# A change to a kernel

A Trainium2 kernel in Tile. Each change is traced through the code before it is run; then its result is given, and at the end why.

## The inputs

The reference program's inputs, by name, type and shape:

~~~text
x: float32 [8, 256, 512]
ctx_2048: float32 [8, 256, 512]
mask_1x1xSxS2_fc1: float32 [1, 1, 256, 256]
mask_Bx1xSxS2_ff1: float32 [8, 1, 256, 256]
L0_xattn_w_q: float32 [512, 512]
L0_xattn_w_k: float32 [512, 512]
L0_xattn_w_v: float32 [512, 512]
L0_xattn_w_o: float32 [512, 512]
L0_xattn_alpha: float32 []
L1_xattn_Wqkv0: float32 [3072, 256]
L1_xattn_Wqkv1: float32 [3072, 256]
L1_xattn_Winj0: float32 [3072, 256]
L1_xattn_Winj1: float32 [3072, 256]
L1_xattn_Wo: float32 [256, 1024]
L1_xattn_bo: float32 [256]
L1_xattn_r_w_bias: float32 [16, 64]
L2_xattn_ln1_s: float32 [512]
L2_xattn_ln1_b: float32 [512]
L2_xattn_w_qkv: float32 [512, 1536]
L2_xattn_b_qkv: float32 [1536]
L2_xattn_w_ao: float32 [512, 512]
L2_xattn_b_ao: float32 [512]
L2_xattn_ln2_s: float32 [512]
L2_xattn_ln2_b: float32 [512]
L2_xattn_w_q: float32 [512, 512]
L2_xattn_b_q: float32 [512]
L2_xattn_w_kv: float32 [512, 1024]
L2_xattn_b_kv: float32 [1024]
L2_xattn_w_co: float32 [512, 512]
L2_xattn_b_co: float32 [512]
L2_xattn_ln3_s: float32 [512]
L2_xattn_ln3_b: float32 [512]
L2_xattn_w1: float32 [512, 2048]
L2_xattn_b1: float32 [2048]
L2_xattn_w2: float32 [2048, 512]
L2_xattn_b2: float32 [512]
L3_xattn_ln1_w: float32 [512]
L3_xattn_ln1_b: float32 [512]
L3_xattn_ln2_w: float32 [512]
L3_xattn_ln2_b: float32 [512]
L3_xattn_maa_x: float32 [512]
L3_xattn_maa_w1: float32 [512, 160]
L3_xattn_maa_w2: float32 [5, 32, 512]
L3_xattn_maa_stack: float32 [1, 5, 512]
L3_xattn_time_decay: float32 [512]
L3_xattn_td_w1: float32 [512, 64]
L3_xattn_td_w2: float32 [64, 512]
L3_xattn_u: float32 [32, 16, 1]
L3_xattn_Wr: float32 [512, 512]
L3_xattn_Wk: float32 [512, 512]
L3_xattn_Wv: float32 [512, 512]
L3_xattn_Wg: float32 [512, 512]
L3_xattn_Wo: float32 [512, 512]
L3_xattn_gn_w: float32 [512]
L3_xattn_gn_b: float32 [512]
L3_xattn_ffn_maa_k: float32 [512]
L3_xattn_ffn_maa_r: float32 [512]
L3_xattn_Wfk: float32 [512, 512]
L3_xattn_Wfr: float32 [512, 512]
L3_xattn_Wfv: float32 [512, 512]
~~~

## The kernel

This version passes the check below. Parts that the changes do not touch are left out, as marked.

~~~python
import math
from contextlib import ExitStack
from itertools import chain
import numpy as _np
import concourse.bass as bass
import concourse.tile as tile
from concourse import mybir
from concourse._compat import with_exitstack
from concourse.masks import make_identity
F32 = mybir.dt.float32
F32R = mybir.dt.float32r
AF = mybir.ActivationFunctionType
# ... lines 13 to 18 left out
H = 512
class K:
# ... lines 21 to 23 left out
    def hi(self, eng, dst, src):
        nc = self.nc
        if eng == "a":
            nc.scalar.copy(dst, src)
# ... lines 28 to 44 left out
def layer0(k, B, ident, xn, xT, cT, wq, wk, wv, woT, alpha, zout):
    tc, nc = k.tc, k.nc
    scale = 1.0 / math.sqrt(H)
    with ExitStack() as ctx:
# ... lines 49 to 54 left out
        with tc.tile_pool(name="l0s", bufs=2, reuse_waits="tile") as sp:
            for (a, b, dh, dl) in ((wk, wq, MTh, MTl), (wv, woT, WVh, WVl)):
                hl = []
                for nm, src in (("a", a), ("b", b)):
# ... lines 59 to 64 left out
                    hl.append((h_, l_))
# ... lines 66 to 132 left out
def layer1(k, B, ident, z, u, w, woT, bo, rwb, zout):
    tc, nc = k.tc, k.nc
    NP = 8
    NU = (B // 2) * NP
    ET = mybir.EngineType
    with ExitStack() as ctx:
# ... lines 139 to 142 left out
        rb = cp.tile([P, NP], F32, name="rb"); nc.sync.dma_start(rb, rwb)
# ... lines 144 to 149 left out
        with tc.tile_pool(name="l1zz", bufs=1, reuse_waits="tile") as zzp:
            zz = zzp.tile([64, 512], F32, name="zz")
            nc.vector.memset(zz, 0.0)
            for i in range(2):
                for bb in range(2):
                    for h in range(2):
                        r = 64 + 2 * bb + h
                        nc.scalar.copy(X2s[i][64:128, bb, h], zz)
# ... lines 158 to 170 left out
        U, A, posts = {}, {}, []
# ... lines 172 to 176 left out
        def acts(bp, q):
            d = A[bp]
            f, c = d["f", q], q % 2
            h_ = zp.tile([P, 2, 512], F32R, tag=f"{q}h", name="zh")
            l_ = zp.tile([P, 2, 512], F32R, tag=f"{q}l", name="zl")
            k.split(h_, l_, f)
            d[q] = h_, l_
            if q == 0:
                d["acc"] = ap_.tile([P, 2, 2, 512], F32, tag="acc", name="acc")
            if q < 2:
                nc.gpsimd.tensor_scalar(d["acc"][:, c], f, 1.0, bot[:, c:c + 1], ALU.mult, ALU.add)
        def weights(un, t, eng="pp"):
            wf = wp.tile([P, 2, 2, 2, P], F32, tag="wf", name="wf")
            nc.sync.dma_start(wf, w[un % NP, :, t])
            wh = wp.tile([P, 2, 2, 2, P], F32R, tag="wh", name="wh", bufs=3)
            wl = wp.tile([P, 2, 2, 2, P], F32R, tag="wl", name="wl", bufs=3)
            for i in range(2):
                k.split(wh[:, i], wl[:, i], wf[:, i], *eng)
            U.setdefault(un, {})["w", t] = wh, wl
        def gemm(un, t, i, part):
            d, a = U[un], A[un // NP]
            hs = slice(i * SH, i * SH + SH)
            if part == 0:
                d["g"] = pg.tile([P, 2, SH], F32, tag="g", name="g")
            ps = d["g"]
            wh, wl = d["w", t]
            for q in (2 * part, 2 * part + 1):
                ah, al = (x[:, :, hs] for x in a[q])
                lh, ll = (x[:, i, q // 2, q % 2] for x in (wh, wl))
                nc.tensor.matmul(ps, lh, ah, start=(q == 0), stop=False)
                nc.tensor.matmul(ps, lh, al, start=False, stop=False)
                nc.tensor.matmul(ps, ll, ah, start=False, stop=(q == 3))
            if part == 0:
                return
            if i == 0:
                if t == 0:
                    d["X1"], d["X2"] = xp.tile([P, 2, 2, 512], F32R, tag="X1", name="X1"), X2s[un % 2]
                elif t == 1:
                    d["K1"], d["K2"] = xp.tile([P, 2, 2, 512], F32R, tag="K1", name="K1"), K2s[un % 2]
                else:
                    d["VT"] = vp.tile([P, 2, 512], F32, tag="VT", name="VT", bufs=1)
            bias = lambda h: rb[h * 64:h * 64 + 64, un % NP:un % NP + 1]
            def act():
                if t == 2:
                    nc.scalar.copy(d["VT"][:, :, hs], ps)
                for h in range(2 if t < 2 else 0):
                    src = ps[h * 64:h * 64 + 64]
                    if t == 0:
                        nc.scalar.activation(d["X1"][0:64, :, h, hs], src, AF.Identity, bias=bias(h))
                    else:
                        nc.scalar.copy(d["K1"][0:64, :, h, hs], src)
            def rest():
                for h in range(2):
                    src = ps[h * 64:h * 64 + 64]
                    if t == 0:
                        nc.vector.scalar_tensor_tensor(d["X1"][64:128, :, h, hs], src, bias(h), d["X1"][0:64, :, h, hs].bitcast(F32), ALU.add, ALU.subtract)
                    else:
                        nc.vector.tensor_tensor(d["K2"][0:64, :, h, hs], src, d["K1"][0:64, :, h, hs].bitcast(F32), ALU.subtract)
                if i == 1:
                    a_, b_ = (d["X2"][0:64], d["X1"][0:64]) if t == 0 else (d["K1"][64:128], d["K1"][0:64])
                    for bb in range(2):
                        k.hi("p", a_[:, bb], b_[:, bb].bitcast(F32))
            posts.append((act, rest if t < 2 else None))
        def turn_v(un, bb):
            d = U[un]
            ps = pg.tile([P, 4, P], F32, tag="g", name="g")
            for j in range(4):
                nc.tensor.transpose(ps[:, j], d["VT"][:, bb, j * P:j * P + P], ident)
            v = d["V", bb] = vp.tile([P, 4, P], F32, tag="V", name="V")
            posts.append((lambda: nc.scalar.copy(v, ps), None))
        def row_max(un, m):
            d = U[un]
            bb, h, it = m // 2 % 2, m % 2, m // 4
            if m == 0:
                d["mc"] = sm.tile([P, 4, 4], F32, name="mc")
            ps = p_s.tile([P, 512], F32, tag="s", name="s")
            nc.tensor.matmul(ps, d["X1"][:, bb, h, it * P:it * P + P], d["K1"][:, bb, h], start=True, stop=True)
            nc.vector.tensor_reduce(d["mc"][:, it, 2 * bb + h:2 * bb + h + 1], ps, AX.X, ALU.max)
        def max_rows(un):
            d = U[un]
# ... lines 257 to 267 stand in the diff
            js = slice(j * P, j * P + P)
            if h == 0:
                d["P", s // 2] = ppl.tile([P, 2, 512], F32, tag="P", name="Pt")
            ps = p_t.tile([P, 512], F32, tag="t", name="t")
            nc.tensor.matmul(ps, d["K1"][:, bb, h, js], d["X1"][:, bb, h], start=True, stop=False)
            nc.tensor.matmul(ps, d["K2"][:, bb, h, js], d["X2"][:, bb, h], start=False, stop=True)
            nc.scalar.activation(d["P", s // 2][:, h], ps, AF.Exp, scale=0.125)
        def pv(un, g):
            d = U[un]
            bb, j = divmod(g, 4)
            if j == 0:
                d["pav"] = p_a.tile([P, 512], F32, tag="av", name="pav")
            pav, Pt = d["pav"], d["P", g]
            for h in range(2):
                nc.tensor.matmul(pav[h * 64:h * 64 + 64], d["V", bb][:, j, h * 64:h * 64 + 64], Pt[:, h], start=(j == 0), stop=(j == 3))
            if j == 1:
                d["Q", bb] = ppl.tile([P, 2, 512], F32, tag="Q", name="Q", bufs=2)
                nc.vector.tensor_tensor(d["Q", bb], d["P", g - 1], Pt, ALU.add)
            elif j > 1:
                nc.vector.tensor_tensor(d["Q", bb], d["Q", bb], Pt, ALU.add)
            if j == 3:
                av = d["av", bb] = ap_.tile([P, 512], F32, tag="av", name="av", bufs=3)
                posts.append((lambda: nc.scalar.copy(av, pav), None))
        def wo_split(un):
            wof = wp.tile([P, SH], F32, tag="wof", name="wof", bufs=1)
            nc.sync.dma_start(wof, woT[:, un % NP])
            wo = U[un]["wo"] = [wp.tile([P, SH], F32R, tag=n, name=n) for n in ("woh", "wol")]
            k.split(*wo, wof, "p", "p")
        def sums(un):
            d = U[un]
            ps = pg.tile([P, 512], F32, tag="g", name="psum")
            for i in range(4):
                nc.tensor.matmul(ps[32 * i:32 * i + 32], ones[:, :32], d["Q", i // 2][:, i % 2], start=True, stop=True, tile_position=(0, 32 * i))
            def spread():
                ss = ap_.tile([P, 512], F32, tag="av", name="ss", bufs=3)
                nc.scalar.copy(ss, ps)
                d1 = dp.tile([4, 512], F32, tag="d1", name="d1")
                for i in range(4):
                    nc.sync.dma_start(d1[i:i + 1], ss[32 * i:32 * i + 1])
                rr = sm.tile([P, 16], F32, tag="rr", name="rr")
                nc.sync.dma_start(rr, d1.rearrange("r (q c) -> (r q) c", c=16))
                d["rr"] = rr
            posts.append((spread, None))
        def sums2(un):
            d = U[un]
            r2 = sm.tile([P, 16], F32, tag="r2", name="r2")
            nc.vector.reciprocal(r2, d["rr"])
            d2 = dp.tile([4, 512], F32, tag="d2", name="d2")
            nc.sync.dma_start(d2.rearrange("r (q c) -> (r q) c", c=16), r2)
            for bb in range(2):
                r_ = d["r", bb] = ap_.tile([P, 512], F32, tag="rb", name="rb_")
                for h in range(2):
                    nc.sync.dma_start(r_[64 * h:64 * h + 64], d2[2 * bb + h:2 * bb + h + 1].broadcast_to((64, 512)))
        def sums_now(un, bb):
            d = U[un]
            ps = p_s.tile([P, 8], F32, tag="s", name="sc")
            for h in range(2):
                for it in range(4):
                    nc.tensor.matmul(ps[:, 4 * h + it:4 * h + it + 1], d["Q", bb][:, h, it * P:it * P + P], ones[:, 0:1], start=True, stop=True)
            r = sm.tile([P, 8], F32, tag="r2", name="r2")
            nc.vector.reciprocal(r, ps)
            D = ppl.tile([P, 2, 512], F32, tag="P", name="D")
            for h in range(2):
                for it in range(4):
                    nc.vector.tensor_scalar(D[:, h, it * P:it * P + P], ident, r[:, 4 * h + it:4 * h + it + 1], None, ALU.mult)
            pr = d["r", bb] = p_t.tile([P, 512], F32, tag="t", name="pr")
            for h in range(2):
                nc.tensor.matmul(pr[64 * h:64 * h + 64], ones[:, :64], D[:, h], start=True, stop=True)
        def heads(un, bb, eng="pp"):
            d = U[un]
            an = d["av", bb]
            nc.vector.tensor_tensor(an, an, d["r", bb], ALU.mult)
            d["a", bb] = [ap_.tile([P, 512], F32R, tag=n, name=n, bufs=1) for n in ("ah", "al")]
            k.split(*d["a", bb], an, *eng)
        def outproj(un, bb, ot):
            d = U[un]
            acc = A[un // NP]["acc"]
            po = pg.tile([P, 512], F32, tag="g", name="po")
            os_ = slice(ot * P, ot * P + P)
            k.mm3(po, [(d["wo"][0][:, os_], d["wo"][1][:, os_], *d["a", bb])])
            posts.append((lambda: nc.vector.tensor_tensor(acc[:, ot, bb], acc[:, ot, bb], po, ALU.add), None))
        def centre(bp, bb):
            d = A[bp]
            acc = d["acc"]
            ps = pg.tile([P, 512], F32, tag="g", name="mu")
            for ot in range(2):
                nc.tensor.matmul(ps, mean, acc[:, ot, bb], start=(ot == 0), stop=(ot == 1))
            s = d["sq", bb] = ppl.tile([P, 2, 512], F32, tag="P", name="sq")
            def post():
                for ot in range(2):
                    x = acc[:, ot, bb]
                    nc.vector.tensor_tensor(x, x, ps, ALU.subtract)
                    nc.scalar.activation(s[:, ot], x, AF.Square)
            posts.append((None, post))
        def variance(bp, bb):
            d = A[bp]
            ps = pg.tile([P, 4], F32, tag="g", name="va")
            for it in range(4):
                for ot in range(2):
                    nc.tensor.matmul(ps[:, it:it + 1], d["sq", bb][:, ot, it * P:it * P + P], mean[:, 0:1], start=(ot == 0), stop=(ot == 1))
            if bb == 0:
                d["va"] = sm.tile([P, 8], F32, tag="va", name="va", bufs=1)
            posts.append((None, lambda: nc.vector.tensor_copy(d["va"][:, 4 * bb:4 * bb + 4], ps)))
        def deviation(bp):
            va = A[bp]["va"]
            nc.scalar.activation(va, va, AF.Sqrt, bias=k.eps)
            nc.vector.reciprocal(va, va)
        def normed(bp, bb):
            d = A[bp]
            D = ppl.tile([P, 2, 4, P], F32, tag="P", name="D")[:, 0]
            for it in range(4):
                nc.vector.tensor_scalar(D[:, it], ident, d["va"][:, 4 * bb + it:4 * bb + it + 1], None, ALU.mult)
            ps = pg.tile([P, 4, P], F32, tag="g", name="rs")
            nc.tensor.matmul(ps, ones, D, start=True, stop=True)
            def post():
                for ot in range(2):
                    x = d["acc"][:, ot, bb]
                    nc.vector.tensor_tensor(x, x, ps.rearrange("p q c -> p (q c)"), ALU.mult)
                nc.scalar.dma_start(zout[2 * bp + bb].rearrange("(t p) l -> p t l", p=P), d["acc"][:, :, bb])
            posts.append((None, post))
        E(tc.manual_schedule(engines={ET.PE, ET.DVE, ET.Pool, ET.Activation}))
        for q in range(4):
            raw(0, q)
            acts(0, q)
        for t in (1, 0, 2):
            weights(0, t, "ap" if t == 2 else "av")
        for un in range(-1, NU + 1):
            cur, nxt, prv = 0 <= un < NU, un + 1 < NU, un >= 1
            end, last = un == NU, un == NU - 1
            bp = (un - 2) // NP
            done = un >= 2 and (un - 2) % NP == NP - 1 and not end
            for s in range(16):
                todo, posts = posts, []
# ... lines 401 to 428 stand in the diff
                        wo_split(un - 1)
                    if s == 6:
                        sums2(un - 1)
                    if s in (9, 12):
# ... lines 433 to 440 stand in the diff
                    if s in (5, 8):
                        variance(bp, s // 8)
                    if s == 10:
                        deviation(bp)
                    if s in (11, 13):
                        normed(bp, s // 13)
                if un + 2 < NU:
                    if s in (4, 8, 14):
                        weights(un + 2, {4: 1, 8: 0, 14: 2}[s])
                    if (un + 2) % NP == 0:
                        b1 = (un + 2) // NP
                        if s in (5, 6):
                            raw(b1, s - 5)
                        if s >= 13:
# ... lines 455 to 462 stand in the diff
                    if s == 10:
                        sums_now(un, 0)
                if end:
                    bp = NU // NP - 1
                    if s == 0:
                        heads(un - 1, 0, "av")
                        outproj(un - 1, 0, 0)
                        outproj(un - 1, 0, 1)
                    if s == 1:
                        sums_now(un - 1, 1)
                        heads(un - 1, 1, "av")
                        centre(bp, 0)
                    if s == 2:
                        outproj(un - 1, 1, 0)
                        outproj(un - 1, 1, 1)
                    if s == 3:
                        variance(bp, 0)
                        centre(bp, 1)
                    if s == 4:
                        variance(bp, 1)
                    if s == 5:
                        deviation(bp)
                        normed(bp, 0)
                        normed(bp, 1)
def ln_rows(k, pool, dst, src, n):
    nc = k.nc
    mv = pool.tile([P, n, 2], F32, tag="mv", name="mv")
    for i in range(n):
        st = pool.tile([P, 6], F32, tag="st", name="st")
        nc.vector.bn_stats(st, src[i])
        nc.vector.bn_aggr(mv[:, i], st)
    sd = pool.tile([P, n], F32, tag="sd", name="sd")
    nc.scalar.activation(sd, mv[:, :, 1], AF.Sqrt, bias=k.eps)
    rd = pool.tile([P, n], F32, tag="rd", name="rd")
    nc.vector.reciprocal(rd, sd)
    for i in range(n):
        nc.vector.tensor_scalar(dst[i], src[i], mv[:, i, 0:1], rd[:, i:i + 1], ALU.subtract, ALU.mult)
def attention(k, B, ident, xin, xout, wq, wk, wv, wo, bq, bk, bv, bo, lns, lnb, mask, kvT):
    tc, nc = k.tc, k.nc
    HD = 32
    scale = 1.0 / math.sqrt(HD)
    self_kv = kvT is None
    NB = B // 2
    with ExitStack() as ctx:
        E = ctx.enter_context
        cp = E(tc.tile_pool(name="atc", bufs=1, reuse_waits="tile"))
        xp = E(tc.tile_pool(name="atx", bufs=2, reuse_waits="tile"))
        qp = E(tc.tile_pool(name="atq", bufs=2, reuse_waits="tile"))
        sp = E(tc.tile_pool(name="atp", bufs=4, reuse_waits="tile"))
        sm = E(tc.tile_pool(name="atm", bufs=4, reuse_waits="tile"))
        pg = E(tc.tile_pool(name="atg", bufs=2, space=PSUM, reuse_waits="tile"))
        p_s = E(tc.tile_pool(name="ats", bufs=2, space=PSUM, reuse_waits="tile"))
        p_a = E(tc.tile_pool(name="ata", bufs=1, space=PSUM, reuse_waits="tile"))
        S, masks = {}, {}
        def load_in(bp):
            d = S[bp] = {}
            xi = d["xi"] = xp.tile([P, 4, H], F32, tag="xi", name="xi", bufs=1)
            for bb in range(2):
                nc.sync.dma_start(xi[:, 2 * bb:2 * bb + 2], xin[2 * bp + bb].rearrange("(t p) e -> p t e", p=P))
        def get_mask(b):
            key = b if mask.shape[0] > 1 else 0
            if key not in masks:
                n = 2 if mask.shape[0] > 1 else 1
                m = xp.tile([P, 2, SH], F32, tag="mk", name="mk", bufs=n)
                nc.sync.dma_start(m, mask[key].rearrange("(t p) j -> p t j", p=P))
                c = xp.tile([P, 2, SH], F32, tag="mc", name="mc", bufs=n)
                nc.gpsimd.tensor_scalar(c, m, 1.0, 10000.0, ALU.subtract, ALU.mult)
                masks[key] = (m, c)
            return masks[key]
        load_in(0)
        def col(nm, a):
            t = cp.tile([P, 4], F32, name=nm)
            nc.sync.dma_start(t, a)
            return t
        s_, b_, q_, k_, v_ = col("lns", lns), col("lnb", lnb), col("bq", bq), col("bk", bk), col("bv", bv)
        sq = cp.tile([P, 4], F32, name="sq")
        nc.vector.tensor_scalar(sq, s_, scale, None, ALU.mult)
        def weight(name, src, sc, bias):
            h_ = cp.tile([P, 4, H], F32R, name=name + "h")
            l_ = cp.tile([P, 4, H], F32R, name=name + "l")
# ... lines 543 to 545 left out
            for c0 in (0, 2):
                f = sp.tile([P, 2, H], F32, tag="T", name="wst")
                nc.sync.dma_start(f, s3[:, c0:c0 + 2])
                f2.append(f)
# ... lines 550 to 619 left out
        def value(bp, tk):
# ... lines 621 to 625 left out
            return lambda: nc.scalar.copy(V, ps), None
# ... lines 627 to 674 left out
        def flip(u, h2):
# ... lines 676 to 681 left out
            nc.scalar.copy(PT, Tp)
# ... lines 683 to 698 left out
        posts = []
        for n in range(-10, NS + 13):
            todo = []
            for f, _ in posts:
# ... lines 703 to 712 left out
            for _, f in posts:
                if f:
                    f()
            for bp in range(NB):
# ... lines 717 to 735 left out
                if not self_kv and -8 <= r < -4:
                    todo.append(load_kv(bp, r + 8))
                if r in (-6, -5):
                    todo += [turn(bp, 2 * (r + 6)), turn(bp, 2 * (r + 6) + 1)]
                if -4 <= r < 12 and r % 4 < 2:
                    todo.append(qk(bp, r // 4 + 1, "qk"[r % 4]))
                if r in (-2, -1, 2, 3):
                    todo.append(value(bp, {-2: 0, -1: 1, 2: 2, 3: 3}[r]))
                o = (20, 21, 22, 23) if last else (22, 23, 26, 27)
                if r + 2 in o:
                    todo.append(load_xr(bp, o.index(r + 2)))
                if r in o:
                    todo.append(outproj(bp, o.index(r)))
# ... lines 749 to 752 left out
            posts = todo
        for _, f in posts:
            f()
def mlp(k, B, ident, xin, xout, w1, b1, w2, b2, lns, lnb):
    tc, nc = k.tc, k.nc
    NB = B // 2
    with ExitStack() as ctx:
# ... lines 760 to 762 left out
        xp = E(tc.tile_pool(name="mlx", bufs=1, reuse_waits="tile"))
# ... lines 764 to 769 left out
        def load(dst, src):
# ... lines 771 to 775 left out
            q_.append(getattr(ins, "ins", ins))
# ... lines 777 to 797 left out
        load(b1t, b1)
# ... lines 799 to 817 left out
        for bp in range(NB):
# ... lines 819 to 827 left out
            for f in range(16):
# ... lines 829 to 837 left out
                prev.append((f, hh, hl))
# ... lines 839 to 867 left out
def layer3a(k, B, ident, xin, gout, oout, st0, s0, w):
    tc, nc = k.tc, k.nc
    with ExitStack() as ctx:
# ... lines 871 to 877 left out
        xp = E(tc.tile_pool(name="tmx", bufs=2, reuse_waits="tile"))
# ... lines 879 to 906 left out
        pm = const("pm", w["c_pm"])
        S, later = {}, []
        def mix(b, j):
# ... lines 910 to 912 left out
            for c2 in range(2):
# ... lines 914 to 918 left out
                out.append(ps)
# ... lines 920 to 936 left out
        def keep(b, nm, n, j, c2):
            if c2 == 0:
                S[b][nm] = ap_.tile([P, 4, SH], F32, tag=nm, name=nm)
            nc.scalar.copy(S[b][nm][:, 2 * c2:2 * c2 + 2], project(b, n, j, c2))
        def proj(b, r):
# ... lines 942 to 958 left out
            elif r == -3:
# ... lines 960 to 967 left out
                for q, (o0, n) in enumerate(((0, 128), (128, 32))):
# ... lines 969 to 973 left out
                    d["xt"].append(t)
# ... lines 975 to 986 left out
            elif r == 1:
# ... lines 988 to 990 left out
                later.append((d["vv"].rearrange("(c p) t -> p c t", p=P), d["v"]))
# ... lines 992 to 1021 left out
            if r in (6, 7):
# ... lines 1023 to 1025 left out
                if r == 7:
                    later.append((gout[b].rearrange("(c p) t -> p c t", p=P), d["g"]))
        def load_A(b, c):
            A = S[b]["A", c] = bp_.tile([P, 16, SH], F32, tag="A", name="A", bufs=3)
# ... lines 1030 to 1032 left out
        def kv(b, c, q):
            A = S[b]["A", c][:, 8 * q:8 * q + 8]
            pmul(k, A, A, S[b]["k"][:, c].unsqueeze(1).broadcast_to((P, 8, SH)))
        def bonus(b, c):
            d = S[b]
            rw = d["rw", c] = p_r.tile([P, 2, SH], F32, tag="rw", name="rw")
            nc.scalar.copy(rw[:, 0], d["r"][:, c])
            nc.scalar.copy(rw[:, 1], d["w"][:, c])
# ... lines 1041 to 1045 left out
        def scan(b, c, q):
            d = S[b]
            A = d["A", c][:, 8 * q:8 * q + 8]
# ... lines 1049 to 1055 left out
        def reduce(b, c, q):
# ... lines 1057 to 1065 left out
            if q == 1:
                for g in range(4):
                    nc.tensor.matmul(po[32 * g:32 * g + 32], pm[:, g], cv, start=False, stop=True, tile_position=(0, 32 * g))
                oT = d["oT", c] = xp.tile([P, SH], F32, tag="oT", name="oT")
                nc.scalar.copy(oT, po)
        def store(b, c):
# ... lines 1072 to 1077 left out
            for it in range(2):
                nc.scalar.copy(on[:, it, c * P:c * P + P].rearrange("p (h m g) -> p h m g", h=8, m=4), pt[:, it].rearrange("p (g m h) -> p h m g", h=8, m=4))
            if c == 3:
                later.append((oout[b].rearrange("(t p) e -> p t e", p=P), on))
# ... lines 1082 to 1103 left out
def layer3b(k, B, ident, xin, gin, oin, xout, st0, w):
    tc, nc = k.tc, k.nc
    NB = B // 2
    with ExitStack() as ctx:
# ... lines 1108 to 1240 left out
        def weave(*gens):
            n = max(g[1] for g in gens)
            for i in range(n):
                for g, m in gens:
                    for _ in range((i + 1) * m // n - i * m // n):
                        next(g, None)
        weave((front(0), 8), (chain(*[weight(n) for n in ("Wfk", "Wfr", "Wfv")]), 9))
        for bp in range(NB):
            for _ in mixes(bp):
# ... lines 1250 to 1253 left out
def tile_kernel(ctx, tc, *aps):
# ... lines 1255 to 1275 left out
    mlp(k, B, ident, xs[3], xs[4], a["w1"], a["b1"], a["w2"], a["b2"], a["ln3_s"], a["ln3_b"])
    layer3a(k, B, ident, xs[4], gs, os_, a["st1"], a["s0"], a)
    layer3b(k, B, ident, xs[4], gs, os_, a["out"], a["st0"], a)
def _layouts(i):
# ... lines 1280 to 1290 left out
    d = {
# ... lines 1292 to 1295 left out
        "b1": cols(l2("b1")), "b2": row(l2("b2")), "b_ao": row(l2("b_ao")), "b_co": row(l2("b_co")),
# ... lines 1297 to 1319 left out
def kernel(**inputs):
# ... lines 1321 to 1327 left out
    for name, v in _layouts(inputs).items():
        v = _np.ascontiguousarray(v)
        arrays[f"in_{name}_dram"] = v
        _ORDER.append(name)
        args.append(nc.dram_tensor(f"in_{name}_dram", v.shape, _mybir.dt.from_np(v.dtype), kind="ExternalInput").ap())
    _ORDER.append("out")
    args.append(nc.dram_tensor("out_0_dram", (8, SH, H), F32, kind="ExternalOutput").ap())
# ... lines 1335 to 1338 left out
~~~

## The check

Each version is built for the chip and then run in the instruction-level simulator with its race detector on. The run must end, and the outputs must be finite and agree with the reference within bounds. A version can fail by a data race, a semaphore race, a deadlock, NaN or inf, wrong values, a read of memory that it has not written, or a refusal by the build. The simulator fills memory that was never written with NaN and refuses most reads of bytes that still belong to an earlier tile. Tile gives a tile its slot at its first write; tiles of one tag take their slots in the order in which the code first writes them, while other ready work may be reordered; a deadlock over slots is found when the kernel is built. The race detector takes semaphore waits and drains, with what follows from them, as order. Queue order serves between TensorE's matmuls and transposes, except in the row-tile case below; on another engine it does not order a compute instruction's write after an earlier compute instruction's read, whatever the distance. It also counts as data races, when nothing orders them, two engines on one PSUM bank and 32-partition quadrant, reads included; two matmuls from different row tiles of one tiling mode into one bank and quadrant; and two Pool instructions in which different Q7 cores both read or both write the same 16 partitions, the cores being counted from each operand's start partition. A wait on an engine's compute instruction covers its earlier compute instructions. Most reads of SBUF or PSUM bytes last written under another tensor's name are refused, padding included.

## Change 1, to the kernel above

~~~diff
--- before.py
+++ after.py
@@ -257,11 +257,9 @@
             pm = p_s.tile([4, 512], F32, tag="s", name="pm")
             for it in range(4):
                 nc.tensor.transpose(pm[:, it * P:it * P + P], d["mc"][:, it], ident)
-            def put():
-                for bb in range(2):
-                    for h in range(2):
-                        nc.scalar.copy(d["X2"][64:68, bb, h], pm)
-            posts.append((put, None))
+            for bb in range(2):
+                for h in range(2):
+                    nc.scalar.copy(d["X2"][64:68, bb, h], pm)
         def probs(un, s):
             d = U[un]
             bb, j, h = s // 8, s // 2 % 4, s % 2
@@ -401,28 +399,35 @@
                 for f, _ in todo:
                     if f:
                         f()
-                g = {0: (1, 0, 0), 1: (1, 0, 1), 2: (1, 1, 0), 3: (1, 1, 1), 4: (0, 0, 0), 5: (0, 0, 1), 6: (0, 1, 0), 7: (0, 1, 1),
+                if s < 6:
+                    for _, f in todo:
+                        if f:
+                            f()
+                if cur and s == 0:
+                    max_rows(un)
+                if nxt and s == 0:
+                    gemm(un + 1, 1, 0, 0)
+                    gemm(un + 1, 1, 0, 1)
+                if cur:
+                    if s in (0, 5):
+                        turn_v(un, s // 5)
+                    probs(un, s)
+                n = (1, 2, 1, 2, 2, 1, 2, 2, 1, 2)
+                if nxt and s >= 6:
+                    for m in range(sum(n[:s - 6]), sum(n[:s - 5])):
+                        row_max(un + 1, m)
+                g = {2: (1, 1, 0), 3: (1, 1, 1), 4: (0, 0, 0), 5: (0, 0, 1), 6: (0, 1, 0), 7: (0, 1, 1),
                      9: (2, 0, 0), 10: (2, 0, 1), 12: (2, 1, 0), 13: (2, 1, 1)}.get(s) if nxt else None
-                if g and s == 0:
+                if g:
                     gemm(un + 1, *g)
-                if cur:
-                    probs(un, s)
-                    if s == 2:
-                        turn_v(un, 1)
-                if nxt and 7 <= s < 15:
-                    row_max(un + 1, 2 * (s - 7))
-                    row_max(un + 1, 2 * (s - 7) + 1)
-                if g and s:
-                    gemm(un + 1, *g)
-                if nxt and s == 15:
-                    turn_v(un + 1, 0)
                 if prv and s == 0:
                     pv(un - 1, 7)
                 if cur and s >= 2 and s % 2 == 0:
                     pv(un, s // 2 - 1)
-                for _, f in todo:
-                    if f:
-                        f()
+                if s >= 6:
+                    for _, f in todo:
+                        if f:
+                            f()
                 if prv and not end:
                     if s == 1:
                         sums(un - 1)
@@ -433,8 +438,6 @@
                         heads(un - 1, s // 12)
                     if s in (11, 12, 14, 15):
                         outproj(un - 1, s // 14, s % 2 if s > 12 else s - 11)
-                if nxt and s == 15:
-                    max_rows(un + 1)
                 if done:
                     if s in (3, 6):
                         centre(bp, s // 6)
@@ -455,8 +458,8 @@
                             acts(b1, s - 13)
                         if s in (13, 14):
                             raw(b1, s - 11)
-                if nxt and s == 0 and un >= 0 and (un + 1) % NP == 0:
-                    acts((un + 1) // NP, 3)
+                        if s == 15:
+                            acts(b1, 3)
                 if last:
                     if s == 9:
                         wo_split(un)
~~~

### Trace

1. The diff, hunk by hunk.
 - Hunk 1, `max_rows`: `put` and its post go; the four `nc.scalar.copy(d["X2"][64:68, bb, h], pm)` are issued at once. Touches PSUM tag `s` and the persistent `X2s`.
 - Hunk 2, the slot body: the second halves of `todo` run early for `s < 6` and late for `s >= 6`. `max_rows(un)` moves to s = 0 of its own unit, and both K gemms of half 0 move to s = 0. `turn_v` moves to s = 0 and 5. `row_max` moves from s = 7..14 to s = 6..15 by the table `n`, and now precedes the gemm of `g`. Touches, among others, tags `g`, `s`, `V`, `X1`, `K1`, `mc`.
 - Hunk 3: the old `max_rows(un + 1)` at s = 15 goes.
 - Hunk 4: `acts(..., 3)` moves from s = 0 to s = 15. Touches tags `3h` and `3l`.

2. Hunk 1. Does `X2[64:68]` arrive before `probs` reads it? At s = 0 the order is `max_rows(un)`, then the gemms and `turn_v`, then `probs(un, 0)`, whose matmul reads `d["X2"][:, bb, h]`. The copies stand earlier in program order, so Tile sees a read after a write. `X2[0:64]` comes from `k.hi("p", a_...)` in the rest of t = 0, i = 1: gemm at s = 7, post at s = 8. The copy shape is unchanged: [4, 512] from `pm`, to start partition 64. `X2s[un % 2]` was last read by `probs(un - 2, 15)`, a whole unit back, which Tile tracks as a write after a read. This closes with the new placement of `max_rows(un)`.

3. Is `mc` complete at that point? `n` = (1, 2, 1, 2, 2, 1, 2, 2, 1, 2) sums to 16. The ranges are s = 6: m 0; s = 7: m 1, 2; s = 8: m 3; s = 9: m 4, 5; s = 10: m 6, 7; s = 11: m 8; s = 12: m 9, 10; s = 13: m 11, 12; s = 14: m 13; s = 15: m 14, 15. All 16 columns exist before the next s = 0, and m = 0 creates `mc` first. The table covers every m once.

4. The K side of `row_max`. K gemms: half 0 at s = 0, both parts in a row, post at s = 1. Half 1 at s = 2 and 3, post at s = 4. At s = 4 both halves of the post run early, including `k.hi` into `K1[64:128]`. So K1 is whole before s = 6, 64 lower and 64 upper partitions, 512 columns.

5. The X side, run by hand. Gemm t = 0, i = 0: part 0 at s = 4, part 1 at s = 5, because `5: (0, 0, 1)` is kept. At s = 5 it creates the tile `d["X1"]` and appends `(act, rest)` to `posts`. At s = 6, `todo` holds that pair. The first loop, `for f, _ in todo`, calls `act`, which writes `d["X1"][0:64, :, h, hs]` on ScalarE. Then `if s < 6` is false at s = 6, so `rest` does not run here.

6. Next at s = 6: `if nxt and s >= 6` issues m = 0, so bb = 0, h = 0, it = 0. Its matmul reads `d["X1"][:, bb, h, it * P:it * P + P]`, that is 128 partitions, columns 0..127. Who has written partitions 64..127? The only printed writer of that range is `nc.vector.scalar_tensor_tensor(d["X1"][64:128, :, h, hs], ...)` in `rest`. That runs in the `if s >= 6` block after `row_max`, after the gemm of `g` and after `pv`. So the matmul reads 64 partitions that nothing has yet written under this tile.

7. Could Tile reorder the two? No: it builds dependencies from the order in which the code accesses the tile, so the matmul followed by the DVE write becomes a write after a read, and the DVE write waits for the matmul. Moreover the body runs under `manual_schedule` for PE and DVE. Could an initial fill cover it? X1 is a fresh `xp.tile` per unit, and the printed presets of partitions 64:128 go to `X2s`, not X1. Lines 158 to 170 precede any X1 tile of the units, so they cannot write it under this name. The old order started `row_max` at s = 7, after the late `rest` of s = 6; the new one starts one slot earlier.

8. First trip: un = -1, `nxt` is true as un + 1 = 0 < NU, s = 6. This is met on every schedule. The bytes of X1[64:128] on the first unit were either never written (NaN) or belong to an earlier pool's tile, such as one of layer 0's; later units that reuse a slot would find an older X1 tile's bytes. Each is a read of memory not written for this tile. K1[64:128] would multiply them, so they also enter the maxima.

9. The other m values. m = 1, 2 at s = 7 follow `rest` of s = 6, so columns 0..255 are whole. For half 1 the gemm ends at s = 7 and its `rest` comes late at s = 8; the first use is it = 2, m = 8, at s = 11. Those close; only m = 0 is early.

10. `turn_v(un, 0)` at s = 0: VT is filled by posts of the t = 2 gemms at s = 10 and 13, run by s = 14 of the previous unit. V for bb 0 is copied at s = 1 and read by `pv(un, 0)` at s = 2. V for bb 1 is copied at s = 6 and read by `pv(un, 4)` at s = 10. VT is rewritten at s = 11, after the transposes of s = 5. Whether the `g` pool has depth for the extra tile cannot be told, since its bufs line is left out; at s = 5 it needs the open gemm tile plus one.

11. Hunk 4: at s = 15 `acts(b1, 2)` and then `acts(b1, 3)` run; `raw(b1, 3)` was at s = 14, so `d["f", 3]` exists. The old `3h` tile was last used by gemms at s = 13 of that unit. The next unit's gemm at s = 0 finds it set, part 1 included. No fault shows here.

12. Weighing: the fault of step 6 is certain, falls in the first trip of layer 1, and comes before any wrong value could reach an output. It should be met as a refused or unwritten read of X1[64:128] by the m = 0 matmul at s = 6. Forecast: it fails, by a read of unwritten memory.

Verdict before the run: it reads memory that it has not written, or goes out of bounds (chance of passing: 4 in 100).

### Result

The version read memory that it had not written, or went out of bounds.

~~~text
RuntimeError: Attempt to read data for sbuf tensor X1_1611 (id: 188) accessed memory that's potentially conflicting with
  - tTh_1164 (line 89, id: 127)
~~~

## Trying a fix

Steps 5 to 8 of the trace found this fault. `X1_1611` is the read tile `X1`, and `tTh_1164` names the earlier owner of its bytes. At s = 6, `rest` must write `X1[64:128]` before the m = 0 matmul reads it.

~~~diff
--- before.py
+++ after.py
@@ -400,5 +400,5 @@
                     if f:
                         f()
-                if s < 6:
+                if s < 7:
                     for _, f in todo:
                         if f:
@@ -425,5 +425,5 @@
                 if cur and s >= 2 and s % 2 == 0:
                     pv(un, s // 2 - 1)
-                if s >= 6:
+                if s >= 7:
                     for _, f in todo:
                         if f:
~~~

At s = 6 both halves of the X1 post precede m = 0, so all 128 partitions of columns 0 to 255 are written. Half 1 arrives at s = 8, before m = 8 at s = 11. The other post that may run earlier, the copy of `variance`, follows its matmuls at s = 5. No tile is added. The left-out buffer counts, or a race that the first stop hid, remain the risk; a pass is likely. Chance of passing: 85 in 100.

The patched version passed the check.

The pass bears out that moving only the second halves of `s = 6` clears the refusal; it was not run on a chip. The patch cures the fault. It gives up having `probs`, `row_max`, the gemm and `pv` of `s = 6` issued ahead of those halves. The forecast's "The other post that may run earlier" is incomplete: in the last trip both `normed` posts of `s = 5` also move. Issuing m = 0 after the late loop is another place; that was not run.

## Why change 1 failed

The rule comes from the check: most reads of bytes last written under another tensor's name are refused, this matmul's among them. In the passing kernel `row_max` began at `s = 7`, after the late loop of `s = 6`, and that place alone put `rest` ahead of it.

A chip would take stale bytes into the 128 row maxima of one `mc` column; whether outputs go wrong is not run and not settled, since the lines that apply the maxima are partly left out.

The trace in hindsight. Step 6 decided it, with step 5 giving the guard and step 8 the first trip. Step 1 is wrong to list as a change that `row_max` "now precedes the gemm of `g`": in the old body `row_max`, at `s = 7` to `14`, already stood before `if g and s:`. It is also wrong that "both K gemms of half 0 move to s = 0": the old table already had `0: (1, 0, 0)`, so only the second part moves, from `s = 1`. The forecast does not rest on either. The result settles step 8's either-or: the bytes belonged to an earlier tile, so they were not unwritten NaN. Step 9 agrees with the patched version, which moves only the `s = 6` slot: m = 8, the first use of half 1, comes at `s = 11`. Step 10 left the depth of tag `g` open on a left-out line; the patched version keeps that order, and it passed. Step 7 leaned partly on the left-out lines 158 to 170, but no `X1` tile of a unit exists yet there.

To carry over. When a consumer moves one slot earlier in a hand-ordered pipeline whose deferred writes run in two places, check for that exact slot which loop runs each deferred writer and whether every partition the consumer reads is written before it.
